# A change to a kernel

A Trainium2 kernel in raw Bass. Each change is traced through the code before it is run; then its result is given, and at the end why.

## The inputs

From the reference program:

~~~python
kernel_name = 'mk_adaln_ffn_d2_seqx_r4_f29fa9'
~~~

The reference program's inputs, by name, type and shape:

~~~text
x: float32 [8, 256, 1024]
condB_thresholds: float32 [8]
condB_deltas: float32 [8]
condB_zeropoints: float32 [8]
itok_B_0_2: int32 [8]
L0_ffn_router_w: float32 [4, 1024]
L0_ffn_A: float32 [4, 16, 1024]
L0_ffn_B: float32 [4, 1024, 16]
L1_cond_W: float32 [1024, 1024]
L1_cond_lora_A: float32 [5, 1024, 32]
L1_cond_lora_B_w: float32 [1024, 32]
L1_ffn_gate: float32 [8, 16]
L1_ffn_kernel: float32 [1024, 1024]
L1_ffn_bias: float32 [1024]
L1_ffn_lora_A: float32 [16, 32, 1024]
L1_ffn_lora_B: float32 [16, 1024, 32]
L1_ffn_lora_A_shared: float32 [32, 1024]
L1_ffn_lora_B_shared: float32 [1024, 32]
~~~

## The kernel

This version passes the check below. Parts that the changes do not touch are left out, as marked.

~~~python
import numpy as np
import concourse.bass as bass
from concourse import mybir
F32 = mybir.dt.float32
F32R = mybir.dt.float32r
I16 = mybir.dt.int16
I32 = mybir.dt.int32
U8 = mybir.dt.uint8
ALU = mybir.AluOpType
ACT = mybir.ActivationFunctionType
AX = mybir.AxisListType.X
P = 128
BATCH = 8
TOK = 256
TT = TOK // P
D = 1024
KT = D // P
G = 8
E, R0 = 4, 16
ER = E * R0
RT = ER + E
R = 32
NL = 16
RG = P // NL
NG = R // RG
LAB = 5
HALF = D // 2
HALVES = 2
STEPS = HALVES * KT
BG = P // R
# ... lines 31 to 33 left out
LORA1 = 0.5
def build(nc, a, out_t, itok):
    arena = [(nc.sbuf_base + 31) // 32 * 32]
    def place(name, shape, dt, at=None, after=0):
        size = int(np.prod(shape[1:])) * mybir.dt.size(dt)
        size = (size + 31) // 32 * 32
        if at is None:
            at = arena[0]
            arena[0] += size
        t = nc.alloc_sbuf_tensor_at(name, shape, dt, offset=at + after)
        return t[:], at
    p_hi, _ = place("p_hi", [P, HALVES, KT, HALF], F32R)
    p_lo, p_lo_at = place("p_lo", [P, HALVES, KT, HALF], F32R)
    p_hi_at = p_lo_at - HALVES * KT * HALF * 4
    half_bytes = KT * HALF * 4
    val, _ = place("val", [P, 3, KT, TOK], F32)
    absx, _ = place("absx", [P, KT, TOK], F32)
    level, _ = place("level", [P, 2, KT, TOK], I16)
    inside, _ = place("inside", [P, 2, KT, TOK], U8)
    xq, _ = place("xq", [P, 2, KT, TOK], F32)
    xbuf, xbuf_at = place("xbuf", [P, 2, KT, TOK], F32)
    x1_hi, x1_at = place("x1_hi", [P, 2, KT, TOK], F32R)
    x1_lo, x1_lo_at = place("x1_lo", [P, 2, KT, TOK], F32R)
    ub, ub_at = place("ub", [P, 2, KT, 2 * R], F32)
    tb, tb_at = place("tb", [2 * R, 2, D], F32)
    uall, _ = place("uall", [P, BATCH, KT, R], F32)
# ... lines 60 to 66 stand in the diff
    par, _ = place("par", [P, 3, G], F32)
    thr, _ = place("thr", [P, G], F32)
    inv, _ = place("inv", [P, G], F32)
    shift, _ = place("shift", [P, G], F32)
    unshift, _ = place("unshift", [P, G], F32)
    width, _ = place("width", [P, G], F32)
    before, _ = place("before", [P, TT, E, E], F32)
    lg, _ = place("lg", [P, TT, E], F32)
    beats, _ = place("beats", [P, TT, E, E], F32)
    ties, _ = place("ties", [P, TT, E, E], F32)
    rank, _ = place("rank", [P, TT, E], F32)
    best, _ = place("best", [P, TT], F32)
    gap, _ = place("gap", [P, TT, E], F32)
# ... lines 80 to 86 stand in the diff
    gmix, _ = place("gmix", [P, BATCH, RG], F32)
    la, _ = place("la", [P, NG, D], F32, p_hi_at)
    lb, _ = place("lb", [P, NG, D], F32, p_lo_at)
    kst, _ = place("kst", [P, KT, HALF], F32, p_hi_at, half_bytes)
    aefft, _ = place("aefft", [P, KT, BATCH * R], F32, p_lo_at, half_bytes)
    alt, _ = place("alt", [P, BATCH // BG, D], F32, p_lo_at, half_bytes + KT * BATCH * R * 4)
    kp_hi, _ = place("kp_hi", [P, KT, HALF], F32R, x1_at)
    kp_lo, _ = place("kp_lo", [P, KT, HALF], F32R, x1_lo_at)
    w_bytes = KT * P * 4
    w_hi = [place(f"w_hi{i}", [P, KT, P], F32R, xbuf_at, 2 * i * w_bytes)[0] for i in range(2)]
    w_lo = [place(f"w_lo{i}", [P, KT, P], F32R, xbuf_at, (2 * i + 1) * w_bytes)[0] for i in range(2)]
    wst, _ = place("wst", [P, KT, P], F32, ub_at)
# ... lines 99 to 116 stand in the diff
    ub_in = [sem("ub_in0"), sem("ub_in1")]
    tb_in = [sem("tb_in0"), sem("tb_in1")]
    t_stored, v_stored = [sem("t_stored0"), sem("t_stored1")], sem("v_stored")
# ... lines 120 to 126 stand in the diff
    kfull, k_sum, kp_hi_made, kp_lo_made = sem("kfull"), sem("k_sum"), sem("kp_hi_made"), sem("kp_lo_made")
    w_hi_made, w_lo_made = sem("w_hi_made"), sem("w_lo_made")
    ufull, u_made = sem("ufull"), sem("u_made")
    ofull, p_hi_made, ofree = sem("ofull"), sem("p_hi_made"), sem("ofree")
    abs_made, levels_made, raised = sem("abs_made"), sem("levels_made"), sem("raised")
    valued, masked, merged, q_made = sem("valued"), sem("masked"), sem("merged"), sem("q_made")
    mid_made, gate_step, gap_made, exp_made = sem("mid_made"), sem("gate_step"), sem("gap_made"), sem("exp_made")
    mg_made, mgt_full, mgt_made = sem("mg_made"), sem("mgt_full"), sem("mgt_made")
    dfull, x1_made, x1_hi_made, x1_lo_made = sem("dfull"), sem("x1_made"), sem("x1_hi_made"), sem("x1_lo_made")
# ... lines 136 to 156 stand in the diff
    k_v = a["k"].rearrange("(o p) (h c) -> h p o c", p=P, c=HALF)
# ... lines 158 to 200 stand in the diff
                sp.wait_ge(ufull, min(n, KT))
                sp.dma_start(wst, w_v[n % KT]).then_inc(w_in, 16)
                if n == 1:
                    sp.wait_ge(kp_hi_made, KT)
                    sp.wait_ge(kp_lo_made, KT)
                    sp.wait_ge(vfull, 1)
                    sp.dma_start(kst, k_v[1]).then_inc(k_in, 16)
                if n == KT + 1:
                    sp.wait_ge(v_made, HALVES)
                    for b in range(BATCH):
                        sp.dma_start(t_dram[b, R:2 * R], tst[3 * R:4 * R, 0]).then_inc(v_stored, 16)
                if n == KT + 2:
                    for s in range(2):
# ... lines 214 to 274 stand in the diff
                    act.wait_ge(ofull, n - 1)
                nc.scalar.activation(w_hi[n % 2], wst, ACT.Copy).then_inc(w_hi_made, 1)
            def kp_split(h):
                for o in range(KT):
                    act.wait_ge(k_sum, h * KT + o + 1)
                    if h == 1 and o == 0:
                        act.wait_ge(ofull, KT)
                    nc.scalar.activation(kp_hi[:, o], kst[:, o], ACT.Copy).then_inc(kp_hi_made, 1)
            def v_rows(h):
                act.wait_ge(vfull, h + 1)
                nc.scalar.activation(tst[3 * R:4 * R, 0, h * HALF:(h + 1) * HALF], misc[3 * R:4 * R], ACT.Copy,
                                     scale=LORA1).then_inc(v_made, 1)
            def gate_exp(c):
                act.wait_ge(gap_made, c + 1)
# ... lines 289 to 421 stand in the diff
                    dve.wait_ge(ofull, n - 1)
                nc.vector.tensor_tensor(w_lo[n % 2], wst, w_hi[n % 2].bitcast(F32), ALU.subtract).then_inc(w_lo_made, 1)
            def k_add(h):
                for o in range(KT):
                    dve.wait_ge(kfull, h * KT + o + 1)
                    nc.vector.tensor_tensor(kst[:, o], sbank[o % 2], kst[:, o], ALU.add).then_inc(k_sum, 1)
            def kp_lo_part(h):
                for o in range(KT):
                    dve.wait_ge(kp_hi_made, h * KT + o + 1)
                    nc.vector.tensor_tensor(kp_lo[:, o], kst[:, o], kp_hi[:, o].bitcast(F32), ALU.subtract).then_inc(kp_lo_made, 1)
            dve.wait_ge(consts_in, 16 * N_CONST)
            nc.vector.tensor_tensor(gmix, gate_rep.unsqueeze(2).to_broadcast([P, BATCH, RG]),
                                    gsel.unsqueeze(1).to_broadcast([P, BATCH, RG]), ALU.mult).then_inc(gmix_made, 1)
            nc.vector.max(thr, par[:, 0])
            nc.vector.reciprocal(inv, par[:, 1])
            nc.vector.tensor_scalar(width, par[:, 1], LEVELS, None, ALU.mult)
            nc.vector.tensor_tensor(shift, par[:, 1], par[:, 2], ALU.mult).then_inc(table_step, 1)
            dve.wait_ge(table_step, 1)
            nc.vector.tensor_scalar(unshift, shift, -1.0, None, ALU.mult).then_inc(tables, 1)
            GATE_STEPS = 10
            def gate(c):
                done = [0]
                def then(ins):
                    done[0] += 1
                    ins.then_inc(gate_step, 1)
                    dve.wait_ge(gate_step, c * GATE_STEPS + done[0])
                mid = midbank[:, 0:TT * RT].rearrange("p (t m) -> p t m", t=TT)
                dve.wait_ge(mid_made, c + 1)
                then(nc.vector.tensor_copy(lg, mid[:, :, ER:RT]))
                then(nc.vector.reduce_max(best, lg, AX))
                nc.vector.tensor_tensor(gap, lg, best.unsqueeze(2).to_broadcast([P, TT, E]), ALU.subtract).then_inc(gap_made, 1)
                mine = lg.unsqueeze(3).to_broadcast([P, TT, E, E])
                other = lg.unsqueeze(2).to_broadcast([P, TT, E, E])
                then(nc.vector.tensor_tensor(ties, other, mine, ALU.is_equal))
                then(nc.vector.tensor_tensor(ties, ties, before, ALU.mult))
                then(nc.vector.tensor_tensor(beats, other, mine, ALU.is_gt))
                then(nc.vector.tensor_tensor(beats, beats, ties, ALU.add))
                then(nc.vector.reduce_sum(rank, beats, AX))
                dve.wait_ge(exp_made, c + 1)
                then(nc.vector.scalar_tensor_tensor(gates, rank, TOP_K, expo, ALU.is_lt, ALU.mult))
                then(nc.vector.reduce_sum(total, gates, AX))
                then(nc.vector.reciprocal(total, total))
                nc.vector.scalar_tensor_tensor(gates, gates, LORA0, total.unsqueeze(2).to_broadcast([P, TT, E]),
                                               ALU.mult, ALU.mult).then_inc(gate_scaled, 1)
# ... lines 466 to 500 stand in the diff
                nc.vector.tensor_tensor(p_lo[:, h, i], obank[n % RING], p_hi[:, h, i].bitcast(F32), ALU.subtract).then_inc(ofree, 1)
                if n == KT - 1:
# ... lines 503 to 604 stand in the diff
                        mm(sbank[i % 2][:, 0:BATCH * R], wst[:, o], aefft[:, o], start=o == 0, stop=False)
                    for q in range(BATCH // BG):
                        last = mm(sbank[i % 2][:, q * P:(q + 1) * P], alt[:, q, i * P:(i + 1) * P], cbd[:, q],
                                  start=False, stop=q == BATCH // BG - 1)
                    last.then_inc(ufull, 1)
# ... lines 610 to 616 stand in the diff
                        pe.wait_ge(kp_lo_made, h * KT + o + 1)
                    mm(obank[n % RING], w_hi[n % 2][:, o], kp_hi[:, o], start=o == 0, stop=False)
                    mm(obank[n % RING], w_hi[n % 2][:, o], kp_lo[:, o], start=False, stop=False)
                    last = mm(obank[n % RING], w_lo[n % 2][:, o], kp_hi[:, o], start=False, stop=o == KT - 1)
# ... lines 621 to 645 stand in the diff
                    for k in range(KT):
                        mm(o, p_hi[:, h, k, at:at + P], x1_hi[:, s, k], start=k == 0, stop=False)
                        mm(o, p_hi[:, h, k, at:at + P], x1_lo[:, s, k], start=False, stop=False)
                        mm(o, p_lo[:, h, k, at:at + P], x1_hi[:, s, k], start=False, stop=False)
                    mm(o, ident, x1_hi[:, s, j], start=False, stop=False)
# ... lines 651 to 668 stand in the diff
    v = {k: np.asarray(x) for k, x in inputs.items()}
    c = np.ascontiguousarray
    i4, i16 = np.arange(E), np.arange(P)
    before = np.broadcast_to((i4[None, :] < i4[:, None]).astype(np.float32), (P, TT, E, E))
    arrays = {
        "xt": c(v["x"].reshape(BATCH * TOK, D).T),
        "par": c(np.broadcast_to(np.stack([v["condB_thresholds"], v["condB_deltas"], v["condB_zeropoints"]]), (P, 3, G))),
        "ra": c(np.concatenate([v["L0_ffn_A"].reshape(ER, D), v["L0_ffn_router_w"]]).reshape(RT, KT, P).transpose(2, 1, 0)),
        "ber": c(v["L0_ffn_B"].transpose(0, 2, 1).reshape(ER, D)),
# ... lines 678 to 681 left out
        "la": c(v["L1_ffn_lora_A"].transpose(1, 0, 2).reshape(NG, P, D).transpose(1, 0, 2)),
        "lb": c(v["L1_ffn_lora_B"].transpose(2, 0, 1).reshape(NG, P, D).transpose(1, 0, 2)),
        "gate_rep": c(np.tile(v["L1_ffn_gate"].T, (RG, 1))),
        "bw": c(np.tile(v["L1_cond_lora_B_w"].reshape(KT, P, R).transpose(1, 0, 2), (1, 1, BG))),
        "al": c(v["L1_cond_lora_A"].reshape(LAB, KT, P, R).transpose(0, 2, 1, 3)),
        "alt": c(v["L1_cond_lora_A"].transpose(0, 2, 1)),
        "bias": c(v["L1_ffn_bias"].reshape(KT, P).T),
        "gsel": (i16[:, None] // NL == np.arange(RG)[None, :]).astype(np.float32),
        "bdmask": (i16[:, None] // R == i16[None, :] // R).astype(np.float32),
        "ident": np.eye(P, dtype=np.float32),
        "before": c(before),
        "itok": c(v["itok_B_0_2"].reshape(1, BATCH)),
    }
    nc = bacc.Bacc("TRN2", target_bir_lowering=False, num_devices=1)
    aps = {k: nc.dram_tensor(f"{k}_in", x.shape, mybir.dt.from_np(x.dtype), kind="ExternalInput").ap() for k, x in arrays.items()}
    out_t = nc.dram_tensor("out_t", (D, BATCH * TOK), F32, kind="ExternalOutput").ap()
    itok = aps.pop("itok")
    build(nc, aps, out_t, itok)
    r = run_bass_kernel_spmd(nc, [{f"{k}_in": x for k, x in arrays.items()}], core_ids=[0])
    return c(r.results[0]["out_t"].T).reshape(BATCH, TOK, D)
~~~

## The check

Each version is built for the chip and then run in the instruction-level simulator with its race detector on. The run must end, and the outputs must be finite and agree with the reference within bounds. A version can fail by a data race, a semaphore race, a deadlock, NaN or inf, wrong values, a read of memory that it has not written, or a refusal by the build. The simulator fills memory that was never written with NaN and refuses most reads of bytes that still belong to an earlier tile.

## Change 1, to the kernel above

~~~diff
--- before.py
+++ after.py
@@ -60,7 +60,7 @@
     ra, _ = place("ra", [P, KT, RT], F32)
     ber, _ = place("ber", [ER, D], F32)
     mg, _ = place("mg", [P, TT, ER], F32)
-    mgt, mgt_at = place("mgt", [ER, TOK], F32)
+    mgt, mgt_at = place("mgt", [ER, 2, TOK], F32)
     zt, zt_at = place("zt", [2 * R, TOK], F32)
     ident, _ = place("ident", [P, P], F32R)
     bias, _ = place("bias", [P, KT], F32)
@@ -80,7 +80,6 @@
     expo, _ = place("expo", [P, TT, E], F32)
     gates, _ = place("gates", [P, TT, E], F32)
     total, _ = place("total", [P, TT], F32)
-    idle, _ = place("idle", [P, 1], F32)
     itok_sb, _ = place("itok_sb", [1, BATCH], I32)
     gate_rep, _ = place("gate_rep", [P, BATCH], F32)
     gsel, _ = place("gsel", [P, RG], F32)
@@ -99,18 +98,18 @@
     ident_raw, _ = place("ident_raw", [P, P], F32, zt_at)
     tst, _ = place("tst", [P, 2, D], F32, tb_at)
     bw, _ = place("bw", [P, KT, P], F32)
-    cbd, _ = place("cbd", [P, BATCH // BG, P], F32)
+    cbd, _ = place("cbd", [P, BATCH // BG, P], F32, mgt_at, TOK * 4)
     bdmask, _ = place("bdmask", [P, P], F32, mgt_at)
     assert arena[0] <= nc.sbuf_usable_end, (arena[0], nc.sbuf_usable_end)
     t_dram = nc.dram_tensor("t_dram", (BATCH, 2 * R, D), F32).ap()
     bank = [nc.alloc_psum_tensor(f"bank{i}", [P, HALF], F32)[:] for i in range(8)]
     obank, sbank = bank[0:4], bank[4:6]
     zbank, midbank = bank[6], bank[7]
-    misc = zbank
+    misc, cbank = zbank, midbank
     mgbank = midbank[:, HALF // 2:HALF]
     sem = nc.alloc_semaphore
-    consts_in, lora_in, lb_in, shared_in, itok_in, alt_in, ra_in = (
-        sem(n) for n in ("consts_in", "lora_in", "lb_in", "shared_in", "itok_in", "alt_in", "ra_in"))
+    consts_in, lora_in, lb_in, shared_in, bw_in, itok_in, alt_in, ra_in = (
+        sem(n) for n in ("consts_in", "lora_in", "lb_in", "shared_in", "bw_in", "itok_in", "alt_in", "ra_in"))
     xq_in = [sem("xq_in0"), sem("xq_in1")]
     k_in, w_in = sem("k_in"), sem("w_in")
     xbuf_in = [sem("xbuf_in0"), sem("xbuf_in1")]
@@ -120,7 +119,7 @@
     out_stored = [sem("out_stored0"), sem("out_stored1")]
     ident_made = sem("ident_made")
     tables, table_step, gmix_made = sem("tables"), sem("table_step"), sem("gmix_made")
-    sfull, sfree = sem("sfull"), sem("sfree")
+    afull, afree, tfull = sem("afull"), sem("afree"), sem("tfull")
     cfull, cbd_made = sem("cfull"), sem("cbd_made")
     vfull, v_made = sem("vfull"), sem("v_made")
     t_made = sem("t_made")
@@ -136,21 +135,34 @@
     gate_scaled = sem("gate_scaled")
     zfull, zt_made = sem("zfull"), sem("zt_made")
     PAIRS = KT // 2
-    RINGS = BATCH - 2
     RING = len(obank)
     N_CONST = 7
-    AHEAD = [(0, 0), (0, 1)]
-    TAKEN = [1, 2, 1, 2, 1, 1, 1, 1, 1, 0, 1, 0, 1, 1, 0, 0]
-    MID0 = 5
-    order = [(c, g) for c in range(2) for g in range(G)][len(AHEAD):]
-    GROUPS = [[order.pop(0) for _ in range(m)] for m in TAKEN]
-    assert not order
+    AHEAD = 5
+    TAKEN = [2, 1, 2, 1, 2, 1, 2, 1, 1, 1, 1, 1, 1, 1, 0, 1] + [0 if i % 5 == 4 else 1 for i in range(50)]
+    ORDER = [(c, g) for c in range(BATCH) for g in range(G)]
+    SLOTS = STEPS + BATCH * KT
+    TAKEN += [0] * (SLOTS - len(TAKEN))
+    assert AHEAD + sum(TAKEN) == len(ORDER)
+    starts = [AHEAD + sum(TAKEN[:i]) for i in range(SLOTS + 1)]
+    GROUPS = [ORDER[starts[i]:starts[i + 1]] for i in range(SLOTS)] + [[]]
+    DONE = [max(i for i in range(SLOTS) if (c, G - 1) in GROUPS[i]) for c in range(BATCH)]
+    MID = {d + 1: c for c, d in enumerate(DONE)}
+    GATE = {d + 2: c for c, d in enumerate(DONE)}
+    TURN = {d + 4: c for c, d in enumerate(DONE)}
+    OUT = {d + 5: c for c, d in enumerate(DONE)}
+    LAYER0 = [[] for b in range(BATCH)]
+    for k, c in OUT.items():
+        first = k + 1 - STEPS - (c - 1) * KT
+        if c:
+            LAYER0[c - 1] = [min(max(at, first + p), KT - 1) for p, at in enumerate((0, 1, 4, 6))]
+    def pairs_after(b, j):
+        return [p for p, at in enumerate(LAYER0[b]) if at == j]
+    def slot(b, j):
+        return STEPS + b * KT + j
     def acc(c):
         return c % 2
     def turn(c, g):
         return acc(c) if g == 0 else 2 if g % 2 else 1 - acc(c)
-    def of_batch(t, u, ahead):
-        return 2 * t + u + ahead, (u + ahead) % 2, t + (u + ahead) // 2
     x_v = a["xt"].rearrange("(k p) t -> p k t", p=P)
     out_v = out_t.rearrange("(k p) t -> p k t", p=P)
     w_v = a["w"].rearrange("(o p) (i c) -> i p o c", p=P, c=P)
@@ -158,43 +170,41 @@
     with nc.allow_non_contiguous_dma(reason="rows of 1 KB and small constants"), nc.Block() as block:
         @block.gpsimd
         def _(pool):
-            for c in range(2):
-                pool.dma_start(xq[:, c], x_v[:, :, c * TOK:(c + 1) * TOK]).then_inc(xq_in[c], 16)
-            with pool.Fori(0, RINGS // 2) as t:
-                for u in range(2):
-                    c, s, k = of_batch(t, u, 2)
+            for c in range(BATCH):
+                if c >= 2:
                     pool.wait_ge(levels_made, (c - 1) * G)
-                    pool.dma_start(xq[:, s], x_v[:, :, bass.ds(c * TOK, TOK)]).then_inc(xq_in[s], 16)
+                    pool.wait_ge(abs_made, c - 1)
+                pool.dma_start(xq[:, c % 2], x_v[:, :, c * TOK:(c + 1) * TOK]).then_inc(xq_in[c % 2], 16)
         @block.sync
         def _(sp):
             for dst, name in ((par, "par"), (gate_rep, "gate_rep"), (gsel, "gsel"), (bdmask, "bdmask"), (ident_raw, "ident"),
                               (before, "before"), (bias, "bias")):
                 sp.dma_start(dst, a[name]).then_inc(consts_in, 16)
-            sp.dma_start(la, a["la"]).then_inc(lora_in, 16)
             sp.dma_start(tst[2 * R:3 * R, 0], a["as"]).then_inc(shared_in, 16)
             sp.dma_start(tst[2 * R:3 * R, 1], a["bst"]).then_inc(shared_in, 16)
             sp.dma_start(kst, k_v[0]).then_inc(k_in, 16)
-            sp.dma_start(bw, a["bw"]).then_inc(shared_in, 16)
+            sp.dma_start(la, a["la"]).then_inc(lora_in, 16)
             sp.dma_start(itok_sb, itok).then_inc(itok_in, 16)
+            sp.dma_start(bw, a["bw"]).then_inc(bw_in, 16)
             sp.dma_start(wst, w_v[0]).then_inc(w_in, 16)
             sp.dma_start(lb, a["lb"]).then_inc(lb_in, 16)
             sp.dma_start(ra, a["ra"]).then_inc(ra_in, 16)
             sp.dma_start(ber, a["ber"]).then_inc(ra_in, 16)
             sp.wait_ge(itok_in, 16)
+            label = [sp.value_load(itok_sb[0:1, b:b + 1], min_val=0, max_val=LAB - 1) for b in range(BATCH)]
             for b in range(BATCH):
-                row = sp.value_load(itok_sb[0:1, b:b + 1], min_val=0, max_val=LAB - 1)
                 sp.dma_start(alt[b % BG * R:(b % BG + 1) * R, b // BG],
-                             a["alt"][bass.ds(row, 1)].rearrange("o r i -> (o r) i")).then_inc(alt_in, 16)
+                             a["alt"][bass.ds(label[b], 1)].rearrange("o r i -> (o r) i")).then_inc(alt_in, 16)
             for g in range(NG):
                 sp.wait_ge(t_made, 2 * (g + 1))
                 for b in range(BATCH):
                     sp.dma_start(t_dram[b, g * RG:(g + 1) * RG], tst[b * RG:(b + 1) * RG, g % 2]).then_inc(t_stored[g % 2], 16)
-            def adapters(b, s):
-                sp.dma_start(ub[:, s, :, 0:R], uall[:, bass.ds(b, 1)].rearrange("p o k r -> p (o k) r")).then_inc(ub_in[s], 16)
-                row = sp.value_load(itok_sb[0:1, bass.ds(b, 1)], min_val=0, max_val=LAB - 1)
-                sp.dma_start(ub[:, s, :, R:2 * R], a["al"][bass.ds(row, 1)].rearrange("o p k r -> p (o k) r")).then_inc(ub_in[s], 16)
-            def rows(b, s):
-                sp.dma_start(tb[:, s], t_dram[bass.ds(b, 1)].rearrange("o r d -> (o r) d")).then_inc(tb_in[s], 16)
+            def adapters(b):
+                s = b % 2
+                sp.dma_start(ub[:, s, :, 0:R], uall[:, b]).then_inc(ub_in[s], 16)
+                sp.dma_start(ub[:, s, :, R:2 * R], a["al"][bass.ds(label[b], 1)].rearrange("o p k r -> p (o k) r")).then_inc(ub_in[s], 16)
+            def rows(b):
+                sp.dma_start(tb[:, b % 2], t_dram[b]).then_inc(tb_in[b % 2], 16)
             for n in range(1, STEPS):
                 sp.wait_ge(w_hi_made, n)
                 sp.wait_ge(w_lo_made, n)
@@ -214,61 +224,62 @@
                         sp.wait_ge(t_stored[s], 16 * BATCH * NG // 2)
                     sp.wait_ge(v_stored, 16 * BATCH)
                     for b in range(2):
-                        rows(b, b)
+                        rows(b)
             sp.wait_ge(w_hi_made, STEPS)
             sp.wait_ge(w_lo_made, STEPS)
             sp.wait_ge(u_made, KT)
             for b in range(2):
-                adapters(b, b)
+                adapters(b)
             for b in range(2):
                 sp.wait_ge(ofull, STEPS - 1 + b)
                 sp.dma_start(xbuf[:, b], x_v[:, :, b * TOK:(b + 1) * TOK]).then_inc(xbuf_in[b], 16)
-            def store(b, s):
+            for b in range(BATCH):
+                if b + 2 < BATCH:
+                    sp.wait_ge(ofull, STEPS + (b + 1) * KT)
+                    adapters(b + 2)
+                    rows(b + 2)
                 sp.wait_ge(ofree, STEPS + (b + 1) * KT)
-                sp.dma_start(out_v[:, :, bass.ds(b * TOK, TOK)], xbuf[:, s]).then_inc(out_stored[s], 16)
-            with sp.Fori(0, RINGS // 2) as t:
-                for u in range(2):
-                    b, s, k = of_batch(t, u, 0)
-                    sp.wait_ge(ofull, STEPS + (b + 1) * KT)
-                    adapters(b + 2, s)
-                    rows(b + 2, s)
-                    store(b, s)
-                    sp.wait_ge(out_stored[s], 16 * (k + 1))
-                    sp.dma_start(xbuf[:, s], x_v[:, :, bass.ds((b + 2) * TOK, TOK)]).then_inc(xbuf_in[s], 16)
-            for b in range(RINGS, BATCH):
-                store(b, b % 2)
+                sp.dma_start(out_v[:, :, b * TOK:(b + 1) * TOK], xbuf[:, b % 2]).then_inc(out_stored[b % 2], 16)
+                if b + 2 < BATCH:
+                    sp.wait_ge(out_stored[b % 2], 16 * (b // 2 + 1))
+                    sp.dma_start(xbuf[:, b % 2], x_v[:, :, (b + 2) * TOK:(b + 3) * TOK]).then_inc(xbuf_in[b % 2], 16)
             for s in range(2):
                 sp.wait_ge(out_stored[s], 16 * BATCH // 2)
         @block.scalar
         def _(act):
-            def magnitude(c, s, k):
-                act.wait_ge(xq_in[s], 16 * (k + 1))
-                if not (isinstance(c, int) and c == 0):
+            def magnitude(c):
+                if c:
                     act.wait_ge(q_made, c)
-                nc.scalar.activation(absx, xq[:, s], ACT.Abs).then_inc(abs_made, 1)
-            def levels(c, s, g):
-                if g >= 2:
+                nc.scalar.activation(absx, xq[:, c % 2], ACT.Abs).then_inc(abs_made, 1)
+            def levels(c, g):
+                if g == 0:
+                    act.wait_ge(xq_in[c % 2], 16 * (c // 2 + 1))
+                if c * G + g >= 2:
                     act.wait_ge(raised, c * G + g - 1)
-                elif not (isinstance(c, int) and c == 0):
-                    act.wait_ge(raised, c * G + g - 1)
-                nc.scalar.activation(level[:, g % 2], xq[:, s], ACT.Copy, scale=inv[:, g:g + 1]).then_inc(levels_made, 1)
-            def raise_levels(c, s, g):
+                nc.scalar.activation(level[:, g % 2], xq[:, c % 2], ACT.Copy, scale=inv[:, g:g + 1]).then_inc(levels_made, 1)
+            def raise_levels(c, g):
                 act.wait_ge(levels_made, c * G + g + 1)
-                first = isinstance(c, int) and c == 0
-                if g == 2 and not first:
+                if c and g == 2:
                     act.wait_ge(mid_made, c)
                 elif g >= 3:
                     act.wait_ge(merged, c * (G - 1) + g - 2)
-                elif g == 1 and not first:
+                elif c and g == 1:
                     act.wait_ge(merged, c * (G - 1))
-                elif g == 0 and not first:
+                elif c and g == 0:
                     act.wait_ge(merged, c * (G - 1) - 1)
-                nc.scalar.activation(val[:, turn(s, g)], level[:, g % 2], ACT.Relu, bias=shift[:, g:g + 1],
+                nc.scalar.activation(val[:, turn(c, g)], level[:, g % 2], ACT.Relu, bias=shift[:, g:g + 1],
                                      scale=par[:, 1, g:g + 1]).then_inc(raised, 1)
-            def quant(c, s, k, g):
+            def quant(c, g):
+                if c == 0 and g == 0:
+                    levels(0, 0)
+                    magnitude(0)
                 if g + 1 < G:
-                    levels(c, s, g + 1)
-                raise_levels(c, s, g)
+                    levels(c, g + 1)
+                elif c + 1 < BATCH:
+                    levels(c + 1, 0)
+                raise_levels(c, g)
+                if c and g == 0:
+                    magnitude(c)
             def weight_hi(n):
                 act.wait_ge(w_in, 16 * (n + 1))
                 if n >= 2:
@@ -289,133 +300,116 @@
                 nc.scalar.activation(expo, gap, ACT.Exp).then_inc(exp_made, 1)
             def gated_out(c):
                 act.wait_ge(mgt_full, c + 1)
-                if not (isinstance(c, int) and c == 0):
-                    act.wait_ge(dfull, c * PAIRS)
-                nc.scalar.activation(mgt, mgbank[0:ER, 0:TOK], ACT.Copy).then_inc(mgt_made, 1)
-            def prologue_quant(c, g):
-                if g == 0:
-                    act.wait_ge(xq_in[c], 16)
-                    levels(c, c, 0)
-                quant(c, c, 0, g)
-                if g == 0 and c:
-                    magnitude(c, c, 0)
+                if c >= 2:
+                    act.wait_ge(dfull, (c - 1) * PAIRS)
+                nc.scalar.activation(mgt[:, c % 2], mgbank[0:ER, 0:TOK], ACT.Copy).then_inc(mgt_made, 1)
+            def gated_steps(k):
+                if k in OUT:
+                    gated_out(OUT[k])
+                if k in GATE:
+                    gate_exp(GATE[k])
+            def x1_part(c, p):
+                act.wait_ge(x1_made, c * PAIRS + p + 1)
+                if c >= 2:
+                    act.wait_ge(ofull, STEPS + (c - 1) * KT)
+                pair = slice(2 * p, 2 * p + 2)
+                nc.scalar.activation(x1_hi[:, c % 2, pair], xbuf[:, c % 2, pair], ACT.Copy).then_inc(x1_hi_made, 1)
+            def rows_out(n):
+                g, h = divmod(n, HALVES)
+                act.wait_ge(tfull, n + 1)
+                if g >= 2 and h == 0:
+                    act.wait_ge(t_stored[g % 2], 16 * BATCH * (g // 2))
+                nc.scalar.activation(tst[0:2 * R, g % 2, h * HALF:(h + 1) * HALF], obank[n % RING][0:2 * R],
+                                     ACT.Copy).then_inc(t_made, 1)
             act.wait_ge(tables, 1)
             nc.scalar.activation(ident, ident_raw, ACT.Copy).then_inc(ident_made, 1)
-            magnitude(0, 0, 0)
-            for o in range(KT):
-                act.wait_ge(sfull, o + 1)
-                nc.scalar.activation(aefft[:, o].rearrange("p (b g r) -> p b g r", b=BATCH, g=NG),
-                                     sbank[o % 2][:, 0:BATCH * R].rearrange("p (g b r) -> p b g r", g=NG, b=BATCH),
-                                     ACT.Copy).then_inc(sfree, 1)
-                if o == KT // 2:
-                    prologue_quant(*AHEAD[0])
-            prologue_quant(*AHEAD[1])
+            quant(*ORDER[0])
             kp_split(0)
             weight_hi(0)
+            quant(*ORDER[1])
+            for m in range(KT // 2):
+                act.wait_ge(afull, m + 1)
+                for i in range(2):
+                    last = nc.scalar.activation(
+                        aefft[:, 2 * m + i].rearrange("p (b g r) -> p b g r", b=BATCH, g=NG),
+                        obank[m][:, i * BATCH * R:(i + 1) * BATCH * R].rearrange("p (g b r) -> p b g r", g=NG, b=BATCH), ACT.Copy)
+                last.then_inc(afree, 1)
+            quant(*ORDER[2])
             for n in range(NG * HALVES):
-                g, h = divmod(n, HALVES)
-                act.wait_ge(sfull, KT + n + 1)
-                if g >= 2 and h == 0:
-                    act.wait_ge(t_stored[g % 2], 16 * BATCH * (g // 2))
-                nc.scalar.activation(tst[0:2 * R, g % 2, h * HALF:(h + 1) * HALF], sbank[n % 2][0:2 * R],
-                                     ACT.Copy).then_inc(t_made, 1)
+                rows_out(n)
+                if n == NG:
+                    quant(*ORDER[3])
+            quant(*ORDER[4])
             v_rows(0)
             for c, g in GROUPS[0]:
-                prologue_quant(c, g)
+                quant(c, g)
             for n in range(STEPS):
                 h, i = divmod(n, KT)
-                for c, g in GROUPS[n + 1] if n + 1 < STEPS else []:
-                    prologue_quant(c, g)
+                for c, g in GROUPS[n + 1]:
+                    quant(c, g)
                 if h == 0:
                     act.wait_ge(ufull, i + 1)
                     nc.scalar.activation(uall[:, :, i], sbank[i % 2][:, 0:BATCH * R].rearrange("p (b r) -> p b r", b=BATCH),
                                          ACT.Copy).then_inc(u_made, 1)
                 if n + 1 < STEPS:
                     weight_hi(n + 1)
-                if n == KT + 1:
-                    gate_exp(0)
-                if n == KT + 3:
-                    gated_out(0)
+                gated_steps(n)
                 act.wait_ge(ofull, n + 1)
                 nc.scalar.activation(p_hi[:, h, i], obank[n % RING], ACT.Copy).then_inc(p_hi_made, 1)
                 if n == KT - 1:
                     kp_split(1)
                     v_rows(1)
-            def x1_part(c, s, p):
-                act.wait_ge(x1_made, c * PAIRS + p + 1)
-                if not (isinstance(c, int) and c < 2):
-                    act.wait_ge(ofull, STEPS + (c - 1) * KT)
-                nc.scalar.activation(x1_hi[:, s, 2 * p:2 * p + 2], xbuf[:, s, 2 * p:2 * p + 2], ACT.Copy).then_inc(x1_hi_made, 1)
-            TAKES = [[], [0], [1, 2], [3], [4, 5], [6], [7], []]
-            def batch(t, u, quants, follows):
-                b, s, _ = of_batch(t, u, 0)
-                n, ns, _ = of_batch(t, u, 1)
-                c, cs, ck = of_batch(t, u, 2)
-                if quants:
-                    act.wait_ge(xq_in[cs], 16 * (ck + 1))
-                    levels(c, cs, 0)
-                    quant(c, cs, ck, 0)
+            for p in range(PAIRS):
+                x1_part(0, p)
+            TAKES = [[], [0], [1], [2], [3], [4], [5], [6, 7]]
+            for b in range(BATCH):
                 for j in range(KT):
                     if j == 0:
                         act.wait_ge(zfull, b + 1)
-                        if not (isinstance(b, int) and b == 0):
+                        if b:
                             act.wait_ge(ofull, STEPS + b * KT)
                         nc.scalar.activation(zt, zbank[0:2 * R, 0:TOK], ACT.Copy).then_inc(zt_made, 1)
-                        if quants:
-                            magnitude(c, cs, ck)
-                        if follows:
-                            gate_exp(n)
-                    if quants and j + 1 < G:
-                        quant(c, cs, ck, j + 1)
-                    if follows:
-                        if j == 2:
-                            gated_out(n)
-                        if 3 <= j < 3 + PAIRS:
-                            x1_part(n, ns, j - 3)
+                    for c, g in GROUPS[slot(b, j) + 1]:
+                        quant(c, g)
                     for m in TAKES[j]:
                         act.wait_ge(ofull, STEPS + b * KT + m + 1)
-                        nc.scalar.activation(xbuf[:, s, m], obank[m % RING][:, 0:TOK], ACT.Identity,
+                        nc.scalar.activation(xbuf[:, b % 2, m], obank[m % RING][:, 0:TOK], ACT.Identity,
                                              bias=bias[:, m:m + 1]).then_inc(ofree, 1)
-            for p in range(PAIRS):
-                x1_part(0, 0, p)
-            with act.Fori(0, RINGS // 2) as t:
-                for u in range(2):
-                    batch(t, u, True, True)
-            batch(RINGS // 2, 0, False, True)
-            batch(RINGS // 2, 1, False, False)
+                    gated_steps(slot(b, j))
+                    for p in pairs_after(b, j - 1) + (pairs_after(b, j) if j == KT - 1 else []):
+                        x1_part(b + 1, p)
         @block.vector
         def _(dve):
-            def value(c, s, g):
+            def value(c, g):
                 dve.wait_ge(raised, c * G + g + 1)
-                v = val[:, turn(s, g)]
+                v = val[:, turn(c, g)]
                 nc.vector.tensor_scalar(v, v, width[:, g:g + 1], unshift[:, g:g + 1], ALU.min, ALU.add).then_inc(valued, 1)
             def mask(c, g):
                 if g == 1:
                     dve.wait_ge(abs_made, c + 1)
+                    if c:
+                        dve.wait_ge(merged, c * (G - 1))
+                elif g >= 3:
+                    dve.wait_ge(merged, c * (G - 1) + g - 2)
                 nc.vector.tensor_scalar(inside[:, g % 2], absx, thr[:, g - 1:g], None, ALU.is_le).then_inc(masked, 1)
-            def before_merge(c, g):
+            def merge(c, g):
                 dve.wait_ge(valued, c * G + g + 1)
                 dve.wait_ge(masked, c * (G - 1) + g)
                 if g >= 2:
                     dve.wait_ge(merged, c * (G - 1) + g - 1)
-            def merge(s, g):
-                nc.vector.copy_predicated(val[:, acc(s)], inside[:, g % 2], val[:, turn(s, g)]).then_inc(merged, 1)
-            def finish(c, s):
+                nc.vector.copy_predicated(val[:, acc(c)], inside[:, g % 2], val[:, turn(c, g)]).then_inc(merged, 1)
+            def finish(c):
                 dve.wait_ge(merged, (c + 1) * (G - 1))
-                nc.vector.scalar_tensor_tensor(val[:, acc(s)], absx, thr[:, G - 1:G], val[:, acc(s)],
+                nc.vector.scalar_tensor_tensor(val[:, acc(c)], absx, thr[:, G - 1:G], val[:, acc(c)],
                                                ALU.is_gt, ALU.mult).then_inc(q_made, 1)
-            def quant(c, s, g):
-                value(c, s, g)
-                if g:
-                    before_merge(c, g)
+            def quant(c, g):
+                value(c, g)
                 if g + 1 < G:
                     mask(c, g + 1)
-                else:
-                    nc.vector.memset(idle, 0.0)
                 if g:
-                    merge(s, g)
+                    merge(c, g)
                 if g + 1 == G:
-                    finish(c, s)
+                    finish(c)
             def weight_lo(n):
                 dve.wait_ge(w_hi_made, n + 1)
                 if n >= 2:
@@ -466,35 +460,39 @@
                 dve.wait_ge(gate_scaled, c + 1)
                 nc.vector.tensor_tensor(mg.rearrange("p t (e r) -> p t e r", e=E), mid[:, :, 0:ER].rearrange("p t (e r) -> p t e r", e=E),
                                         gates.unsqueeze(3).to_broadcast([P, TT, E, R0]), ALU.mult).then_inc(mg_made, 1)
-            def x1_sum(c, s, k, p):
+            def x1_sum(c, p):
                 dve.wait_ge(dfull, c * PAIRS + p + 1)
                 if p == 0:
-                    dve.wait_ge(xbuf_in[s], 16 * (k + 1))
-                pair = xbuf[:, s, 2 * p:2 * p + 2].rearrange("p k t -> p (k t)")
+                    dve.wait_ge(xbuf_in[c % 2], 16 * (c // 2 + 1))
+                pair = xbuf[:, c % 2, 2 * p:2 * p + 2].rearrange("p k t -> p (k t)")
                 nc.vector.tensor_tensor(pair, sbank[p % 2], pair, ALU.add).then_inc(x1_made, 1)
-            def x1_part(c, s, p):
+            def x1_part(c, p):
                 dve.wait_ge(x1_hi_made, c * PAIRS + p + 1)
-                nc.vector.tensor_tensor(x1_lo[:, s, 2 * p:2 * p + 2], xbuf[:, s, 2 * p:2 * p + 2],
-                                        x1_hi[:, s, 2 * p:2 * p + 2].bitcast(F32), ALU.subtract).then_inc(x1_lo_made, 1)
-            for c, g in AHEAD:
-                quant(c, c, g)
+                pair = slice(2 * p, 2 * p + 2)
+                nc.vector.tensor_tensor(x1_lo[:, c % 2, pair], xbuf[:, c % 2, pair], x1_hi[:, c % 2, pair].bitcast(F32),
+                                        ALU.subtract).then_inc(x1_lo_made, 1)
+            quant(*ORDER[0])
             dve.wait_ge(k_in, 16)
             k_add(0)
             kp_lo_part(0)
             weight_lo(0)
+            quant(*ORDER[1])
+            quant(*ORDER[2])
             dve.wait_ge(cfull, 1)
             for q in range(BATCH // BG):
-                last = nc.vector.scalar_tensor_tensor(cbd[:, q], misc[:, q * P:(q + 1) * P], LORA1, bdmask, ALU.mult, ALU.mult)
+                last = nc.vector.scalar_tensor_tensor(cbd[:, q], cbank[:, q * P:(q + 1) * P], LORA1, bdmask, ALU.mult, ALU.mult)
             last.then_inc(cbd_made, 1)
+            quant(*ORDER[3])
+            quant(*ORDER[4])
             for n in range(STEPS):
                 h, i = divmod(n, KT)
                 if n == KT - 1:
                     dve.wait_ge(k_in, 32)
                     k_add(1)
                 for c, g in GROUPS[n]:
-                    quant(c, c, g)
-                if n == KT + 1:
-                    gate(0)
+                    quant(c, g)
+                if n in GATE:
+                    gate(GATE[n])
                 if n + 1 < STEPS and n + 1 != KT:
                     weight_lo(n + 1)
                 dve.wait_ge(p_hi_made, n + 1)
@@ -503,102 +501,102 @@
                     weight_lo(KT)
                     kp_lo_part(1)
             for p in range(PAIRS):
-                x1_sum(0, 0, 0, p)
-                x1_part(0, 0, p)
-            def batch(t, u, quants, follows):
-                n, ns, nk = of_batch(t, u, 1)
-                c, cs, _ = of_batch(t, u, 2)
+                x1_sum(0, p)
+                x1_part(0, p)
+            for b in range(BATCH):
                 for j in range(KT):
-                    if follows:
-                        if 3 <= j < 3 + PAIRS:
-                            x1_sum(n, ns, nk, j - 3)
-                        if 4 <= j < 4 + PAIRS:
-                            x1_part(n, ns, j - 4)
-                    if quants:
-                        quant(c, cs, j)
-                    if follows and j == 0:
-                        gate(n)
-            with dve.Fori(0, RINGS // 2) as t:
-                for u in range(2):
-                    batch(t, u, True, True)
-            batch(RINGS // 2, 0, False, True)
+                    for p in pairs_after(b, j - 1):
+                        x1_sum(b + 1, p)
+                    for p in pairs_after(b, j - 2):
+                        x1_part(b + 1, p)
+                    for c, g in GROUPS[slot(b, j)]:
+                        quant(c, g)
+                    if slot(b, j) in GATE:
+                        gate(GATE[slot(b, j)])
+                for p in pairs_after(b, KT - 2):
+                    x1_part(b + 1, p)
+                for p in pairs_after(b, KT - 1):
+                    x1_sum(b + 1, p)
+                    x1_part(b + 1, p)
         @block.tensor
         def _(pe):
             mm = nc.tensor.matmul
             gm = gmix.rearrange("p b r -> p (b r)")
             pe.wait_ge(gmix_made, 1)
-            pe.wait_ge(lora_in, 16)
-            for o in range(KT):
-                if o >= 2:
-                    pe.wait_ge(sfree, o - 1)
-                for g in range(NG):
-                    last = mm(sbank[o % 2][:, g * BATCH * RG:(g + 1) * BATCH * RG], la[:, g, o * P:(o + 1) * P], gm, start=True, stop=True)
-                last.then_inc(sfull, 1)
             def k_update(h):
                 for o in range(KT):
                     if o >= 2:
                         pe.wait_ge(k_sum, h * KT + o - 1)
-                    elif h == 0:
-                        pe.wait_ge(sfree, KT - 1 + o)
-                    else:
+                    elif h:
                         pe.wait_ge(u_made, KT - 1 + o)
                     mm(sbank[o % 2], tst[2 * R:3 * R, 0, o * P:(o + 1) * P], tst[2 * R:3 * R, 1, h * HALF:(h + 1) * HALF],
                        start=True, stop=True).then_inc(kfull, 1)
             def v_product(h):
                 pe.wait_ge(k_sum, (h + 1) * KT)
                 if h == 0:
-                    pe.wait_ge(cbd_made, 1)
+                    pe.wait_ge(bw_in, 16)
                 else:
                     pe.wait_ge(v_made, 1)
                 for o in range(KT):
                     last = mm(misc, bw[:, o], kst[:, o], start=o == 0, stop=o == KT - 1)
                 last.then_inc(vfull, 1)
-            pe.wait_ge(shared_in, 48)
+            pe.wait_ge(shared_in, 32)
+            pe.wait_ge(k_in, 16)
             k_update(0)
-            pe.wait_ge(sfree, KT)
+            pe.wait_ge(lora_in, 16)
             for o in range(KT):
-                last = mm(misc[:, 0:BATCH * R], bw[:, o], aefft[:, o], start=o == 0, stop=o == KT - 1)
+                at = o % 2 * BATCH * R
+                for g in range(NG):
+                    last = mm(obank[o // 2][:, at + g * BATCH * RG:at + (g + 1) * BATCH * RG], la[:, g, o * P:(o + 1) * P], gm,
+                              start=True, stop=True)
+                if o % 2:
+                    last.then_inc(afull, 1)
+            v_product(0)
+            pe.wait_ge(bw_in, 16)
+            pe.wait_ge(afree, KT // 2)
+            for o in range(KT):
+                last = mm(cbank[:, 0:BATCH * R], bw[:, o], aefft[:, o], start=o == 0, stop=o == KT - 1)
             last.then_inc(cfull, 1)
             pe.wait_ge(lb_in, 16)
             for n in range(NG * HALVES):
                 g, h = divmod(n, HALVES)
-                if n < 2:
-                    pe.wait_ge(k_sum, KT - 1 + n)
-                else:
-                    pe.wait_ge(t_made, n - 1)
-                mm(sbank[n % 2][0:2 * R], gm, lb[:, g, h * HALF:(h + 1) * HALF], start=True, stop=True).then_inc(sfull, 1)
-            v_product(0)
+                if n >= RING:
+                    pe.wait_ge(t_made, n - RING + 1)
+                mm(obank[n % RING][0:2 * R], gm, lb[:, g, h * HALF:(h + 1) * HALF], start=True, stop=True).then_inc(tfull, 1)
             pe.wait_ge(ra_in, 32)
-            def mid(c, s):
+            def mid(c):
                 pe.wait_ge(q_made, c + 1)
-                if not (isinstance(c, int) and c == 0):
-                    pe.wait_ge(mg_made, c)
+                if c:
+                    pe.wait_ge(mgt_made, c)
                 for t in range(TT):
                     for k in range(KT):
-                        last = mm(midbank[:, t * RT:(t + 1) * RT], val[:, acc(s), k, t * P:(t + 1) * P], ra[:, k],
+                        last = mm(midbank[:, t * RT:(t + 1) * RT], val[:, acc(c), k, t * P:(t + 1) * P], ra[:, k],
                                   start=k == 0, stop=k == KT - 1)
                 last.then_inc(mid_made, 1)
             def gated_turn(c):
                 pe.wait_ge(mg_made, c + 1)
-                if not (isinstance(c, int) and c == 0):
-                    pe.wait_ge(mgt_made, c)
+                if c == 0:
+                    pe.wait_ge(ident_made, 1)
                 for t in range(TT):
                     last = mm(mgbank[0:ER, t * P:(t + 1) * P], mg[:, t], ident.bitcast(F32), start=True, stop=True)
                 last.then_inc(mgt_full, 1)
             def layer0(c, p):
                 pe.wait_ge(mgt_made, c + 1)
-                if not (isinstance(c, int) and c == 0 and p < 2):
+                if c * PAIRS + p >= 2:
                     pe.wait_ge(x1_made, c * PAIRS + p - 1)
                 for k in (2 * p, 2 * p + 1):
-                    last = mm(sbank[p % 2][:, k % 2 * TOK:(k % 2 + 1) * TOK], ber[:, k * P:(k + 1) * P], mgt, start=True, stop=True)
+                    last = mm(sbank[p % 2][:, k % 2 * TOK:(k % 2 + 1) * TOK], ber[:, k * P:(k + 1) * P], mgt[:, c % 2], start=True, stop=True)
                 last.then_inc(dfull, 1)
             pe.wait_ge(alt_in, 16 * BATCH)
+            pe.wait_ge(cbd_made, 1)
             for n in range(STEPS):
                 h, i = divmod(n, KT)
+                if n in MID:
+                    mid(MID[n])
                 if h == 0:
                     pe.wait_ge(w_in, 16 * (n + 1))
                     if i < 2:
-                        pe.wait_ge(t_made, NG * HALVES - 1 + i)
+                        pe.wait_ge(k_sum, KT - 1 + i)
                     else:
                         pe.wait_ge(u_made, i - 1)
                     for o in range(KT):
@@ -610,7 +608,9 @@
                 if n == KT - 1:
                     k_update(1)
                 pe.wait_ge(w_lo_made, n + 1)
-                if n >= RING:
+                if n < RING:
+                    pe.wait_ge(t_made, NG * HALVES - RING + 1 + n)
+                else:
                     pe.wait_ge(ofree, n - RING + 1)
                 for o in range(KT):
                     if i == 0:
@@ -621,25 +621,21 @@
                 last.then_inc(ofull, 1)
                 if n == KT - 1:
                     v_product(1)
-                if n == MID0:
-                    mid(0, 0)
-                if n == KT + 2:
-                    pe.wait_ge(ident_made, 1)
-                    gated_turn(0)
+                if n in TURN:
+                    gated_turn(TURN[n])
             for p in range(PAIRS):
                 layer0(0, p)
-            def batch(t, u, follows):
-                b, s, sk = of_batch(t, u, 0)
-                n, ns, _ = of_batch(t, u, 1)
+            for b in range(BATCH):
+                s = b % 2
                 pe.wait_ge(x1_made, (b + 1) * PAIRS)
-                pe.wait_ge(ub_in[s], 32 * (sk + 1))
+                pe.wait_ge(ub_in[s], 32 * (b // 2 + 1))
                 for k in range(KT):
                     last = mm(zbank[0:2 * R, 0:TOK], ub[:, s, k], xbuf[:, s, k], start=k == 0, stop=k == KT - 1)
                 last.then_inc(zfull, 1)
-                if follows:
-                    mid(n, ns)
                 pe.wait_ge(x1_lo_made, (b + 1) * PAIRS)
                 for j in range(KT):
+                    if slot(b, j) in MID:
+                        mid(MID[slot(b, j)])
                     h, at = j // (KT // 2), j % (KT // 2) * P
                     pe.wait_ge(ofree, STEPS + b * KT + j - RING + 1)
                     o = obank[j % RING][:, 0:TOK]
@@ -651,18 +647,12 @@
                     mm(o, ident, x1_lo[:, s, j], start=False, stop=False)
                     if j == 0:
                         pe.wait_ge(zt_made, b + 1)
-                        pe.wait_ge(tb_in[s], 16 * (sk + 1))
+                        pe.wait_ge(tb_in[s], 16 * (b // 2 + 1))
                     mm(o, tb[:, s, j * P:(j + 1) * P], zt, start=False, stop=True).then_inc(ofull, 1)
-                    if follows:
-                        if j == 1:
-                            gated_turn(n)
-                        if 2 <= j < 2 + PAIRS:
-                            layer0(n, j - 2)
-            with pe.Fori(0, RINGS // 2) as t:
-                for u in range(2):
-                    batch(t, u, True)
-            batch(RINGS // 2, 0, True)
-            batch(RINGS // 2, 1, False)
+                    if slot(b, j) in TURN:
+                        gated_turn(TURN[slot(b, j)])
+                    for p in pairs_after(b, j):
+                        layer0(b + 1, p)
 def kernel(**inputs):
     import concourse.bacc as bacc
     from concourse.bass_utils import run_bass_kernel_spmd
~~~

### Trace

1. Hunks in order.
 - `mgt` becomes `[ER, 2, TOK]`; `idle` is dropped.
 - `cbd` moves to `mgt_at + TOK*4`; `cbank` names `midbank`; `bw_in` is new.
 - `afull`, `afree`, `tfull` replace `sfull`, `sfree`.
 - The schedule becomes tables: `GROUPS`, `MID`, `GATE`, `TURN`, `OUT`, `LAYER0`.
 - Pool and SP loops are unrolled; `label` holds eight values; `la` loads later.
 - ACT: quant waits, `aefft` copies from `obank`, row copies from `obank`, new `x1_part` places.
 - DVE: the memset goes, `mask` gains waits, `cbd` reads `cbank`, batches are unrolled.
 - PE: A products and rows move to `obank`, `mid` moves in the step, `mgt[:, c % 2]` is read, batches are unrolled.

2. Space. `mgt` grows from 1024 to 2048 bytes, `cbd` gives back 2·128·4 = 1024, and `idle` gives back 32. The arena shrinks by 32 bytes.

3. Tables. The first 16 entries of `TAKEN` sum to 19 and the next 50 to 40; with 5 ahead that is 64, so the assert holds.
 - `DONE` = 1, 6, 15, 24, 34, 44, 54, 64.
 - `MID` = 2, 7, 16, 25, 35, 45, 55, 65; `GATE` = 3, 8, 17, 26, 36, 46, 56, 66.
 - `TURN` = 5, 10, 19, 28, 38, 48, 58, 68; `OUT` = 6, 11, 20, 29, 39, 49, 59, 69.
 - `LAYER0[0..3]` = 0,1,4,6; `LAYER0[4]` = 2,3,4,6; `LAYER0[5]` = 4,5,6,7; `LAYER0[6]` = 6,7,7,7; `LAYER0[7]` is empty.
 - ACT's highest index is `slot(7,7)+1` = 80, and `GROUPS` has 81 entries.

4. Does `mgt` overwrite live `cbd` or `bdmask`? `bdmask` is bytes 0–511, `cbd` 1024–2047. `gated_out(0)` writes bytes 0–1023 after `mgt_full` 1, which follows PE's `cbd_made` wait, so `bdmask` is finished. `gated_out(1)` runs at n=11, after ACT has waited `ufull` 8, the last `cbd` reader. From c=2, `act.wait_ge(dfull, (c - 1) * PAIRS)` covers `layer0(c-2)`. At c=2 that is 4, issued before batch 0, while the copy is at slot 20. No overlap is unordered.

5. PSUM in the prologue. Each A bank holds two 256-column halves and each of the four products is a single start/stop matmul, so clearing bits harms no accumulation. ACT reads `obank[m]` after `afull` m+1; PE next writes those banks for rows, after `afree` 4. The Trainium skill (PSUM page) states ACT's queue is strict FIFO, and the increment sits on the second copy of the pair.
 Rows reuse a bank at n≥4 after `t_made` n-3. Step n<4 waits `t_made` 5+n, the row last using bank n. `cbank` in bank 7 is read by DVE before `cbd_made`, which PE awaits before `mid(0)`. `sbank` passes from `k_update` to u under `k_sum` 7 and 8. These close.

6. Prologue order, deadlock? DVE `quant` 0 needs ACT's first raise and `abs_made`; ACT gives both before `kp_split(0)`. PE `k_update(0)` needs only `k_sum`. ACT then does group 1 and the `aefft` copies, which need only PE. DVE group 2 waits ACT after those copies; PE's `cfull` needs `afree`, not DVE group 2. `v_product(0)` needs `k_sum` 8 and `bw_in`. ACT group 3 raises after `merged` 1, group 4 after 2, groups 5 and 6 after 3 and 4; DVE supplies these in groups 1 to 4. No cycle.

7. Steps. ACT runs `GROUPS[n+1]`, DVE `GROUPS[n]`.
 - n=1: ACT group 8 is (1,0); its `magnitude` waits `q_made` 1, which DVE gives from group 7 at n=1, before DVE waits `p_hi_made` 2.
 - n=2: ACT group 10 is (1,2) and waits `mid_made` 1; PE runs `mid(0)` at the top of n=2 after `q_made` 1.
 - n=3: ACT group 12 wants `merged` 9; DVE merges group 10 before `gate(0)`. ACT then reaches `gate_exp(0)`.
 - n=6: ACT group 16 wants `q_made` 2, from DVE groups 14 and 15 at n=6. `gated_out(0)` follows PE's turn at n=5.
 - n=7: `mid(1)` needs `mgt_made` 1 from ACT n=6. DVE's `k_add(1)` precedes group 16, but ACT group 17 wants only `merged` 14, given at n=6. `k_update(1)` then gets `u_made` 8.
 - n=8: ACT group 18 wants `mid_made` 2, already given; `gate(1)` gets its exponent.
 Nothing waits forever.

8. Quantizer buffers. `raise_levels(c,0)` rewrites the previous batch's even scratch after its g=6 merge (`7c-1`); g=1 waits `7c`; g=2 waits `mid_made` c, since 1-acc holds the previous result; g≥3 waits the merge two earlier. `level` alternates under `raised`. `inside[(g+1)%2]` waits merge g-1, and g=1 waits `7c`; g=2 follows that wait on DVE. `absx` is overwritten after `q_made` c. Pool reloads `xq` after all eight levels and the magnitude of c-2. The removed memset was only an instruction; its neighbouring `valued`, `masked` and `merged` waits stand inside `merge`, so the read-after-write that the Vector engine page warns of is held by semaphores.

9. `unshift` is read by DVE without waiting `tables`. `value` waits `raised` 1, and ACT waited `tables` before raising. Closed.

10. Gate bank 7. `mid(c)` waits `mgt_made` c, so ACT's read of `mgbank` and DVE's reads of batch c-1 are over; this also orders `mg` reuse. `gated_turn(c)` waits `mg_made` c+1. The OUT slot of c-1 always precedes MID of c (20 before 25, 59 before 65).

11. Batches. In b=0, PE waits `ofree` 13 at j=0; j=4 needs 17, given by ACT at j=1. DVE's sixteen increments precede `x1_lo_made`, which PE waits first, so ACT cannot stand in for DVE's count.
 Middle, b=4: `mgt_made` 6 comes at j=1, `layer0(5,0)` at j=2, DVE sums at j=3, ACT makes hi at end of j=3, DVE makes lo at j=4.
 Last, b=6: `gated_out(7)` at j=5, pair 0 at 6, pairs 1–3 at 7. Pair 2 wants `x1_made` 29, summed at DVE j=7. Pair 3 wants 30: DVE first does lo of pair 0, which needs ACT hi at its j=7, then sums pair 1. ACT needs only `ofull` from j=7, issued before `layer0`. It ends.

12. Remaining buffers. `x1_hi[c%2]` waits `ofull` of batch c-2; `x1_lo` follows it. `sbank` waits the sum two pairs back. `xbuf` reload waits `out_stored`, and the sum waits `xbuf_in`. `ub` and `tb` reload after `ofull` of the batch using that slot. `label` is read after `itok_in`; eight live values on SP meet no stated limit, and the Trainium skill does not say one. Shared rows now need 32, matching two loads; `N_CONST` 7 matches seven.

13. Forecast. No fault was met. The riskiest new access is `mgt[:, 1]` over `cbd`, closed by ACT's `ufull` 8 before n=11; next is the bank 7 reuse, closed by `mgt_made`. The version should pass, with some residual risk in the long schedule.

Verdict before the run: it passes the check (chance of passing: 85 in 100).

### Result

The version passed the check.

## Why change 1 passed

A near version failed with a data race:

~~~text
PsumBankConflict: PSUM bank conflict (core 0): Activation READ(bank7) and the earlier PE WRITE(bank7) both use PSUM bank 7, partitions 0-31, and nothing orders them: the earlier instruction is PE instruction #329 and engine Activation is only synchronized with PE instructions through #296.
Prior Instruction I-2585 :  PE Matmult out=[dt.float32@bank7_set+68:[[512, 128], [1, 68]]] in=[dt.float32@ra_62_set:[[544, 128], [1, 68]], dt.float32@val_51_set+2176:[[6144, 128], [1, 128]]] start_tensor_calc=True stop_tensor_calc=False tile_size=(128, 128) tile_position=(0, 0) 
[cut]
~~~

From that version to this one:

~~~diff
--- before.py
+++ after.py
@@ -151,5 +151,9 @@
     TURN = {d + 4: c for c, d in enumerate(DONE)}
     OUT = {d + 5: c for c, d in enumerate(DONE)}
-    LAYER0 = [[0, 1, 4, 6]] * (BATCH - 2) + [[KT - 1] * PAIRS, []]
+    LAYER0 = [[] for b in range(BATCH)]
+    for k, c in OUT.items():
+        first = k + 1 - STEPS - (c - 1) * KT
+        if c:
+            LAYER0[c - 1] = [min(max(at, first + p), KT - 1) for p, at in enumerate((0, 1, 4, 6))]
     def pairs_after(b, j):
         return [p for p, at in enumerate(LAYER0[b]) if at == j]
@@ -564,5 +568,5 @@
                 pe.wait_ge(q_made, c + 1)
                 if c:
-                    pe.wait_ge(mg_made, c)
+                    pe.wait_ge(mgt_made, c)
                 for t in range(TT):
                     for k in range(KT):
@@ -572,7 +576,5 @@
             def gated_turn(c):
                 pe.wait_ge(mg_made, c + 1)
-                if c:
-                    pe.wait_ge(mgt_made, c)
-                else:
+                if c == 0:
                     pe.wait_ge(ident_made, 1)
                 for t in range(TT):
~~~

The place where the near version broke is bank 7. `mid(c)` writes `midbank`, while `gated_out(c-1)` makes ScalarE read `mgbank`, the upper half of that same bank. The columns differ, but the Trainium skill says bank and partition quadrant decide a collision, not the address. In `mid`, `pe.wait_ge(mgt_made, c)` holds the new products until that copy ends; DVE's reads end earlier, because `gated_turn` waits `mg_made`.

The near version had `pe.wait_ge(mg_made, c)` there, and nothing on PE waited `mgt_made` before `mid(1)`; only `gated_turn(1)` and `layer0` did, later. Its message names a PE write at column 68 with `val` offset 2176 = 2048 + 128: `val` slot 1, t=1, k=0.

The printed matmuls number 64 in the prologue, 34 in each of steps 0 to 6, 16 in `mid(0)` and 2 in `gated_turn(0)`: 320. The ninth of `mid(1)` is #329. #296 is the last matmul of the seventh u product, which ACT awaits through `ufull` at n=6. `gated_out` is ACT's only read of bank 7, and `gated_out(1)` awaits a turn that PE issues after `mid(1)`, so the reader is `gated_out(0)`.

Before change 1 the same `mg_made` wait was safe, since `layer0(c-1, ·)` had already awaited `mgt_made` c on PE. Change 1 issues `mid(1)` at n=7, ahead of every `layer0`.

On a chip. No chip run of this version is shown, and a pass in the simulator leaves that open.

The trace in hindsight. The forecast was right, and step 10 decided it: `mid(c)` waits `mgt_made` c. Its slots recount correctly, with every OUT of c-1 before MID of c.

Step 11 is false in "ACT needs only `ofull` from j=7": `x1_part(7, 0)` also waits `x1_made` 29. DVE sums that pair before it waits for the hi part, so the conclusion stands. Step 6 says that `k_update(0)` needs only `k_sum`; PE also waits `gmix_made`, `shared_in` and `k_in` ahead of it, which DVE's first operation and the loads give, so no cycle arises there.

The tables of step 3, the byte ranges of step 4 and the counts of steps 5 to 9 agree with the code. Step 12 left eight live `label` values on SP to no stated limit; the pass settles that for the build and simulator. Step 13 ranked bank 7 second, while the near run failed there.

To carry over. When work is rescheduled so that a PSUM write moves ahead of the wait that once covered it indirectly against another engine's read of the same bank and partition quadrant, find that wait, and check that the writing engine still waits for that read, there or earlier, before the new write, even where the columns are disjoint.
